# Mixed-tile hidden products reworked to row-major matmuls plus a transpose, with a new PSUM region, reused staging memory, and retimed loads and pipeline steps

A Trainium2 kernel in raw Bass, reviewed for correctness before it was run.

## The reference

~~~python
import numpy as np
import jax
import jax.numpy as jnp
def _softmax(x, axis=-1):
    return jax.nn.softmax(x, axis=axis)
def _gelu(x):
    return jax.nn.gelu(x, approximate=True)
def _silu(x):
    return jax.nn.silu(x)
def _sigmoid(x):
    return jax.nn.sigmoid(x)
def _layernorm(x, axis=-1, eps=1e-05):
    m = jnp.mean(x, axis=axis, keepdims=True)
    v = jnp.var(x, axis=axis, keepdims=True)
    return (x - m) / jnp.sqrt(v + eps)
def _scatter_add(tgt, idx, src, axis=0):
    return tgt.at[idx].add(src)
def _segment_sum(src, seg, n):
    return jax.ops.segment_sum(src, seg, n)
kernel_name = 'mk_flamingo_gated_d1_seqx_r4_9af99c'
def setup_inputs(seed: int=0):
    np.random.seed(seed)
    _w = jnp.asarray
    def _rec_inputs():
        import jax
        import jax.numpy as jnp
        _rk = jax.random.key(seed)
        x = -0.0003929 + 0.9999 * jax.random.normal(jax.random.fold_in(_rk, 1), (8, 256, 256), jnp.float32)
        _lenS = 256 - jax.random.randint(jax.random.fold_in(_rk, 7), (8,), 0, max(1, 256 // 4) + 1, jnp.int32)
        _lenS2 = 120 - jax.random.randint(jax.random.fold_in(_rk, 8), (8,), 0, max(1, 120 // 4) + 1, jnp.int32)
        _ctx_1024P = jax.random.normal(jax.random.fold_in(_rk, 11), (8, 16, 256), jnp.float32)
        _ctx_1024c = jax.random.dirichlet(jax.random.fold_in(_rk, 511), 0.3 * jnp.ones((16,), jnp.float32), (8, 120))
        _ctx_1024t = jnp.einsum('bsk,bkd->bsd', _ctx_1024c, _ctx_1024P)
        _ctx_1024t = _ctx_1024t * jax.lax.rsqrt(jnp.mean(jnp.square(_ctx_1024t)) + 1e-12) * 0.953939
        ctx_1024 = 2.81802e-05 + 1.00001 * (_ctx_1024t + 0.3 * jax.random.normal(jax.random.fold_in(_rk, 611), (8, 120, 256), jnp.float32))
        _g = jax.random.normal(jax.random.fold_in(_rk, 9001), (2, 1), jnp.float32)
        _g = jnp.sign(_g) * jnp.maximum(jnp.abs(_g), 1.0) + (_g == 0) * 1.0
        g_xattn = _g[0]
        g_ffn = _g[1]
        return (x, ctx_1024, g_xattn, g_ffn)
    x, ctx_1024, g_xattn, g_ffn = _rec_inputs()
    def _L0_xattn_setup():
        import jax, jax.numpy as jnp
        import numpy as np
        QUERY_DIM = 256
        HIDDEN_DIM = 256
        key = jax.random.key(seed)
        k1, k2, k3, k4 = jax.random.split(key, 4)
        query = jax.random.normal(k1, (8, 512, QUERY_DIM), dtype=jnp.float32)
        info = jax.random.normal(k2, (8, 512, HIDDEN_DIM), dtype=jnp.float32)
        bound = 1.0 / np.sqrt(QUERY_DIM)
        W = jax.random.uniform(k3, (HIDDEN_DIM, QUERY_DIM), jnp.float32, -bound, bound)
        b = jax.random.uniform(k4, (HIDDEN_DIM,), jnp.float32, -bound, bound)
        return {'query': query, 'info': info, 'W': W, 'b': b}
    _L0_xattn_all = _L0_xattn_setup()
    _L0_xattn_in = {k: v for k, v in _L0_xattn_all.items() if k in ('W', 'b')}
    del _L0_xattn_all
    def _L0_ffn_setup():
        import jax, jax.numpy as jnp
        import numpy as np
        N_HEADS = 4
        key = jax.random.key(seed)
        k1, k2, k3, k4 = jax.random.split(key, 4)
        dmodel, n_experts, expert_size = (256, 64, 128)
        B, S = (4, 512)
        x = jax.random.normal(k1, (B, S, dmodel), dtype=jnp.float32)
        expert_sel = jax.random.normal(k2, (n_experts, dmodel), dtype=jnp.float32) * dmodel ** (-0.5)
        keys = jax.random.normal(k3, (n_experts, dmodel, expert_size), dtype=jnp.float32) * dmodel ** (-0.5)
        values = jax.random.normal(k4, (n_experts, expert_size, dmodel), dtype=jnp.float32) * (n_experts * expert_size) ** (-0.5)
        return {'x': x, 'expert_sel': expert_sel, 'keys': keys, 'values': values}
    _L0_ffn_all = _L0_ffn_setup()
    _L0_ffn_in = {k: v for k, v in _L0_ffn_all.items() if k in ('expert_sel', 'keys', 'values')}
    del _L0_ffn_all
    return {'x': x, 'ctx_1024': ctx_1024, 'g_xattn': g_xattn, 'g_ffn': g_ffn, 'L0_xattn_W': _L0_xattn_in['W'], 'L0_xattn_b': _L0_xattn_in['b'], 'L0_ffn_expert_sel': _L0_ffn_in['expert_sel'], 'L0_ffn_keys': _L0_ffn_in['keys'], 'L0_ffn_values': _L0_ffn_in['values']}
def reference(x, ctx_1024, g_xattn, g_ffn, L0_xattn_W, L0_xattn_b, L0_ffn_expert_sel, L0_ffn_keys, L0_ffn_values):
    import jax
    import jax.numpy as jnp
    def _L0_xattn_ref(query, info, W, b):
        import jax, jax.numpy as jnp
        import numpy as np
        QUERY_DIM = 256
        HIDDEN_DIM = 256
        q = jnp.einsum('bsq,hq->bsh', query, W) + b
        scores = jax.nn.softmax(jnp.einsum('bsh,bmh->bsm', q, info), axis=-1)
        return jnp.einsum('bsm,bmh->bsh', scores, info)
    def _L0_ffn_ref(x, expert_sel, keys, values):
        import jax, jax.numpy as jnp
        import numpy as np
        N_HEADS = 4
        B, S, d = x.shape
        n_experts = keys.shape[0]
        xf = x.reshape(-1, d)
        N = xf.shape[0]
        logits = xf @ expert_sel.T
        sel = jax.nn.sigmoid(logits)
        sel_val, sel_idx = jax.lax.top_k(sel, N_HEADS)
        gates = jnp.zeros((N, n_experts), dtype=x.dtype)
        gates = gates.at[jnp.arange(N)[:, None], sel_idx].set(sel_val)
        h = jnp.einsum('nd,kde->nke', xf, keys)
        scores = jax.nn.relu(h) * gates[:, :, None]
        out = jnp.einsum('nke,kev->nv', scores, values)
        return out.reshape(B, S, -1)
    x = x + jnp.tanh(g_xattn[0]) * _L0_xattn_ref(_layernorm(x, axis=-1), ctx_1024, L0_xattn_W, L0_xattn_b)
    x = x + jnp.tanh(g_ffn[0]) * _L0_ffn_ref(_layernorm(x, axis=-1), L0_ffn_expert_sel, L0_ffn_keys, L0_ffn_values)
    return x
_drawn_inputs = setup_inputs
def setup_inputs(seed=0):
    import zlib
    import numpy as np
    out = dict(_drawn_inputs(seed))
    spreads = {}
    factors = {}
    for name, (base, spread) in spreads.items():
        noise = np.random.default_rng([zlib.crc32(name.encode()), seed]).standard_normal(out[name].shape)
        drawn = base * np.exp(spread * noise) if base else spread * noise
        out[name] = jnp.asarray(drawn.astype(out[name].dtype))
    for name, factor in factors.items():
        out[name] = (out[name] * factor).astype(out[name].dtype)
    return out
~~~

## The kernel before

This version passed the check below.

Parts that the change does not touch are left out, as marked.

~~~python
from contextlib import ExitStack
import concourse.bass as bass
from concourse import mybir
from concourse.bass import ds
F32 = mybir.dt.float32
BF16 = mybir.dt.bfloat16
I32 = mybir.dt.int32
U32 = mybir.dt.uint32
ALU = mybir.AluOpType
ACT = mybir.ActivationFunctionType
AX = mybir.AxisListType
P = 128
EPS = 1e-5
TABLES = "natural_log_exp_and_others"
class At:
    def __init__(self, offset, register=None, step=0):
        self.offset, self.register, self.step = offset, register, step
    def __add__(self, n):
        return At(self.offset + n, self.register, self.step)
    def __sub__(self, n):
        return self + -n
    @property
    def value(self):
        return self.offset if self.register is None else self.register * self.step + self.offset
    def div(self, n):
        return At(self.offset // n, self.register, self.step // n)
    def mod(self, n):
        return self.offset % n
def after(engine, semaphore, count, each=1):
    if not isinstance(count, At):
        count = At(count)
# ... lines 32 to 34 left out
def flamingo_block(nc, x, ctx, g_xattn, g_ffn, w_q, b_q, expert_sel, keys, values, out):
    B, S, D = x.shape
    M = ctx.shape[1]
    E = expert_sel.shape[0]
    F = keys.shape[2]
    K = 4
    N = B * S
    C = D // P
    T = N // P
    TB = S // P
    MS = M + E
    OS = D + E
    W = D + 1
    Q = 4
    H = P // Q
    PITCH = P + N
    NOWHERE = float(1 << 20)
    FR = 2
    FE = 16
    RB = 5
    R = 10
    ALONE = 40
    MIXED = "eeqeeqeeeqeeqeeqe" * 2
    GROUPS = 2
    TILES = ALONE + len(MIXED)
    QUADS = MIXED.count("q")
    GE, GQ = (MIXED.count(kind) // GROUPS for kind in "eq")
    V = 2
    REST = 25
    RING = 3
    PAIRS = R // 2
    UNITS = N * K // H - Q * Q
    SPARE = Q * (QUADS + REST * V)
    PAIR = 2 * M
    PT = 2 * TB
    ADDED = (1, 3, 6, 8, 10, 12, 14)
    LATE = 24
    FREE_KEYS, FREE_VALUES = 56, (50, 61)
    LATE_LOADS = 5
# ... lines 74 to 79 left out
    x_slots = nc.dram_tensor("x_slots", [E * PITCH, W], F32).ap()
    slot_blocks = x_slots.rearrange("(e b r) w -> e b (r w)", e=E, r=FR)
    y_rows = nc.dram_tensor("y_rows", [N * K, D], F32).ap()
    y_tiles = y_rows.rearrange("(t p k) d -> p t (k d)", p=P, k=K)
    with ExitStack() as stack:
        def sb(name, shape, dt=F32):
            return stack.enter_context(nc.sbuf_tensor(name, shape, dt))
        def sem(name):
            return stack.enter_context(nc.semaphore(name))
        bank = stack.enter_context(nc.psum_tensor("bank", [P, 8, 512], F32))
# ... lines 90 to 106 left out
        routing = sb("routing", [P, Q * C * F])
        keys_now = [shared[:, 2 * RING * P:2 * RING * P + Q * C * F].rearrange("p (a f) -> p a f", a=Q),
                    routing[:].rearrange("p (a f) -> p a f", a=Q)]
        values_now = sb("values_now", [P, 2, Q, D])
# ... lines 111 to 113 left out
        sel_sb = by_place[0:E]
        result_at = by_place[:, 0:TILES + REST * V].bitcast(U32)
        gate = by_place[:, D - T * K:D].rearrange("p (t k) -> p t k", t=T)
        sel_stats = sb("sel_stats", [E, 6])
# ... lines 118 to 122 left out
        gate_neg = sb("gate_neg", [P, 1])
        ident = sb("ident", [P, P])
        eps_col = sb("eps_col", [P, 1])
        ones_bf = sb("ones_bf", [P, P], BF16)
# ... lines 127 to 138 left out
        rstd1 = sb("rstd1", [P, T])
        xT = sb("xT", [P, 2 * RING, D])
        top_dot = sb("top_dot", [P, T])
        neg_max = sb("neg_max", [P, T])
        probs = sb("probs", [P, 2, M])
        row_sum = sb("row_sum", [P, T])
        inv_sum = sb("inv_sum", [P, T])
        probsT = sb("probsT", [M, 2, P])
        stats2 = sb("stats2", [P, T, 6])
        mv2 = sb("mv2", [P, T, 2])
        ln2 = sb("ln2", [P, T])
        rstd2 = sb("rstd2", [P, T])
        top = sb("top", [P, T, 8])
        top_at = sb("top_at", [P, 2, 8], U32)
        chosen = sb("chosen", [P, 4, K, E], BF16)
        picked = routing[:, 0:2 * K * E].rearrange("p (t k e) -> p t k e", t=2, k=K)
        own_dot, logit, odds, score = (
            routing[:, (K + n) * 2 * E:(K + n + 1) * 2 * E].rearrange("p (t e) -> p t e", t=2) for n in range(4))
        pos_i = sb("pos_i", [P, T * K], I32)
        on_diag = sb("on_diag", [E, E])
        end_at = sb("end_at", [E, 1])
        count_i = sb("count_i", [E, 2], I32)
        units_f = sb("units_f", [E, 1])
        units_bf = sb("units_bf", [E, 1], BF16)
        unit_end = sb("unit_end", [E, 1])
        unit_start = sb("unit_start", [E, 1])
        lead = sb("lead", [E, 1])
        done = sb("done", [E, UNITS])
        unit_of = sb("unit_of", [E, UNITS])
        row_f = sb("row_f", [1, UNITS])
        alone_rows = sb("alone_rows", [1, ALONE], I32)
        mixed_rows = sb("mixed_rows", [1, GROUPS, GE + Q * GQ], I32)
        expert_of = sb("expert_of", [1, SPARE], I32)
# ... lines 172 to 175 left out
        y_sb = rows[:, R:2 * R, 0:D]
        xgT = xT
        yg = keys_sb[:].rearrange("p (t a) f -> p t (a f)", t=T)
        diag = values_sb[:].rearrange("p e d -> p (e d)")[:, 0:len(ADDED) * K * P].rearrange(
            "p (t k n) -> p t k n", t=len(ADDED), k=K)
        pX, pPT, pO, rank_ps = bank[:, 0, 0:D], bank[0:M, 5, 0:P], bank[:, 6, 0:OS], bank[:, 4, 0:E]
        pS, pStat = bank[:, 2, 0:MS], bank[0:2, 3, 0:PT * P]
        ctx_ps = bank[:, 7, 0:C * PAIR]
        pBias, pCS = bank[0:2, 1, 0:PAIR], bank[0:M, 1, 256:256 + 2 * E]
        pSel, pBq = bank[:, 1, 256:256 + C * E], bank[:, 1, 0:C]
        def pT(i): return bank[:, i, :]
        def pH(i): return bank[:, (3, 6, 7)[i], 0:2 * P]
        def pY(i): return bank[:, 4 + i, :]
        def pSum(i): return bank[:, 6 + i, 0:D]
        end_ps, total_ps = bank[0:E, 5, 2 * UNITS:2 * UNITS + 1], bank[0:1, 5, 2 * UNITS + 4:2 * UNITS + 5]
        lead_ps, expert_ps = (bank[0:1, 5, n * UNITS:(n + 1) * UNITS] for n in (0, 1))
        ctx_in = [sem(f"ctx_in{i}") for i in range(B // 2)]
        x_in = [sem(f"x_in{i}") for i in range(B)]
        wq_in, bq_in, sel_in, g_in, weights_in = (sem(f"{n}_in") for n in ("wq", "bq", "sel", "g", "weights"))
        ident_ok, ident_zero, ones_ok, consts_ok, g_exp, g_own, tanh_ok = (
            sem(n) for n in ("ident_ok", "ident_zero", "ones_ok", "consts_ok", "g_exp", "g_own", "tanh_ok"))
        sel_own, sel_ok, sel_T, selT_ok, bq_T, wsum_ok, bq_ok = (
            sem(n) for n in ("sel_own", "sel_ok", "sel_T", "selT_ok", "bq_T", "wsum_ok", "bq_ok"))
        c_T, c_Tc, c_M, c_Mc, c_B, c_Bc, c_S, c_Sc = (
            sem(f"c_{n}") for n in ("T", "Tc", "M", "Mc", "B", "Bc", "S", "Sc"))
        a_stats, a_var, a_ln, a_std, a_rstd, a_st, a_stc = (
            sem(f"a_{n}") for n in ("stats", "var", "ln", "std", "rstd", "st", "stc"))
        a_T, a_Tc, a_S, a_dot, a_max, a_exp, a_PT, a_PTc, a_inv, a_O, a_x2 = (
            sem(f"a_{n}") for n in ("T", "Tc", "S", "dot", "max", "exp", "PT", "PTc", "inv", "O", "x2"))
        b_own, b_u, b_stats, b_var, b_ln, b_rstd, b_odds, b_score, b_top, b_at, b_hot = (
            sem(f"b_{n}") for n in ("own", "u", "stats", "var", "ln", "rstd", "odds", "score", "top", "at", "hot"))
        p_R, p_picked, p_pos, p_row, p_rows = (sem(f"p_{n}") for n in ("R", "picked", "pos", "row", "rows"))
        scattered = [sem(f"scattered{i}") for i in range(RB)]
        padding_ok, padded, late_in = sem("padding_ok"), sem("padded"), sem("late_in")
        r_count, r_own, r_first, r_units, r_end, r_unit, r_block, r_table, gates_ok = (
            sem(n) for n in ("r_count", "r_own", "r_first", "r_units", "r_end", "r_unit", "r_block", "r_table",
                             "gates_ok"))
        xg_in, first_in = [sem(f"xg_in{i}") for i in range(PAIRS)], sem("first_in")
        e_T, e_Tc, e_H, e_h, e_Y, e_y, e_at, e_keys, e_values = (
            sem(f"e_{n}") for n in ("T", "Tc", "H", "h", "Y", "y", "at", "keys", "values"))
        y_out = [sem(f"y_out{i}") for i in range(PAIRS)]
        yg_in = [sem(f"yg_in{i}") for i in range(4)]
        experts_done, diag_ok, y_sum, y_added, y_mixed, out_done = (
            sem(n) for n in ("experts_done", "diag_ok", "y_sum", "y_added", "y_mixed", "out_done"))
        CONSTS = 11
        TABLE = 4
        block = stack.enter_context(nc.Block())
        def live(t):
            return 0 <= t < T
        own_tiles = [t for t in range(T) if t not in ADDED]
        ALONE_LAST = 3
        mixed_groups = [own_tiles[n:n + 2] for n in range(0, len(own_tiles) - ALONE_LAST, 2)]
# ... lines 228 to 235 left out
        CONTEXT_T = {1: 1, 4: 2, 8: 3}
        CONTEXT_M = {0: 1, 2: 2, 5: 3, 9: 4}
        CONTEXT_BS = {1: 1, 3: 2, 6: 3, 10: 4}
        STAT_T = {1: 1, 3: 2, 6: 3, 10: 4}
        def ahead(t):
            return 0 <= t < 2
        def placed_in(s):
            return [t for t in (s - 3, s - 2) if live(t) and ahead(t) == (t == s - 2)]
        def kind_of(t):
            return "e" if t < ALONE else MIXED[t - ALONE] if t < TILES else "q"
        def expert_at(t):
            return sum(kind_of(s) == "e" for s in range(t))
        def quad_at(t):
            return sum(kind_of(s) == "q" for s in range(t))
        quad_tiles = [t for t in range(TILES) if kind_of(t) == "q"]
        def slots_in(p):
            def landed(pair):
                return sum(16 if kind_of(t) == "e" else 16 * Q for t in (2 * pair, 2 * pair + 1) if t)
            return At(sum(landed(n) for n in range(p.mod(PAIRS), p.offset + 1, PAIRS)), p.register, 2 * 16 * Q)
        def rows_by(p):
            return min(2 * p + 2, p + 3, TILES // 2) if p >= 0 else 1
        def hidden_by(p):
            return min(p + 1 + (p > 1), TILES // 2)
        def parts_of(p):
            return [slice(0, 1), slice(1, 2)] if p == 0 else [slice(0, 2)]
        def place_of(part, ring, last=RING - 1):
            return last if part.start else ring
        def begun(by, p):
            return range(by(p - 1) if p or by is rows_by else 0, by(p))
        def rest_used(eng):
            eng.wait_ge(r_table, TABLE)
            return nc.values_load_multi_w_load_instructions(
                used_i[0:1, 1:2], engines=[eng.engine], min_val=0, max_val=REST * V,
                skip_runtime_bounds_check_because="it follows from a sum over experts of ceil((count - P) / H)")[1][0]
        def block_experts(eng, quad, quads):
            experts = nc.values_load_multi_w_load_instructions(
                expert_of[0:1, ds((quad.value) * Q, Q * quads)], engines=[eng.engine], min_val=0, max_val=E - 1,
                skip_runtime_bounds_check_because="they are sums over one expert's number at most")[1]
            return [experts[Q * n:Q * n + Q] for n in range(quads)]
        def rest_turns(eng, turn, used):
            with eng.If(used > 0):
                with eng.Fori(0, REST // PAIRS) as i:
                    for n in range(PAIRS):
                        with eng.If(used > i * R + n * V):
                            turn(At(TILES // 2 + n, i, PAIRS), At(QUADS + n * V, i, R))
        @block.sync
        def _(sp):
            def context_in(n):
                b = slice(2 * n, 2 * n + 2)
                sp.dma_start(ctx_sb[:, b, 0:D], ctx[b].rearrange("b m d -> m b d")).then_inc(ctx_in[n], 16)
            def tokens_in(b):
                sp.dma_start(xs[:, TB * b:TB * (b + 1), :].rearrange("p s d -> p (s d)"),
                             x_batches[:, b, :]).then_inc(x_in[b], 16)
            context_in(0)
            tokens_in(0)
            sp.dma_start(wq_sb, w_q.rearrange("(c p) q -> p c q", p=P)).then_inc(wq_in, 16)
            tokens_in(1)
            for n in range(1, B // 2):
# ... lines 294 to 298 left out
            def weights(n):
                sp.dma_start(keys_sb[:, n * C:(n + 8) * C, :], k_src[:, n * C:(n + 8) * C, :]).then_inc(weights_in, 16)
                sp.dma_start(values_sb[:, n:n + 8, :], v_src[:, n:n + 8, :]).then_inc(weights_in, 16)
            for n in range(0, E - LATE, 8):
                weights(n)
            def late_keys_in(first, last):
                sp.dma_start(keys_sb[:, first * C:last * C, :], k_src[:, first * C:last * C, :]).then_inc(late_in, 16)
            def late_values_in(first, last):
                sp.dma_start(values_sb[:, first:last, :], v_src[:, first:last, :]).then_inc(late_in, 16)
            sp.wait_ge(padding_ok, 2)
            for e in range(0, E, FE):
                sp.dma_start(slot_blocks[e:e + FE, 0:P // FR, :].rearrange("e b w -> b e w"),
                             padding[P // 4:P - P // 4].rearrange("b (e w) -> b e w", e=1).broadcast_to([P // FR, FE, FR * W])
                             ).then_inc(padded, 16)
            def rows_at(table, count):
                return nc.values_load_multi_w_load_instructions(
                    table, engines=[sp.engine], min_val=0, max_val=E * PITCH - P,
                    skip_runtime_bounds_check_because="they are slots of the expert or the padding in front")[1]
            def buffer_free(p):
                after(sp, e_h, p - PAIRS + 1, 2)
            def load_last(t, first):
                sp.dma_start(xg[:, t % R, :], x_slots[ds(first, P), :]).then_inc(xg_in[t % R // 2] if t else first_in, 16)
            def load_blocks(t, firsts):
                for a, first in enumerate(firsts):
                    sp.dma_start(xg[a * H:(a + 1) * H, t % R, :], x_slots[ds(first, H), :]).then_inc(xg_in[t % R // 2], 16)
            def turn_alone(first, at_rows=None):
                at_rows = at_rows or rows_at(alone_rows[0:1, first:first + R], R)
                for u in range(R):
                    if u % 2 == 0:
                        buffer_free(At((first + u) // 2))
                    load_last(first + u, at_rows[u])
            def group_mixed(n):
                at_rows = rows_at(mixed_rows[0:1, n, :], GE + Q * GQ)
                e, q = 0, GE
                each = len(MIXED) // GROUPS
                for t in range(ALONE + n * each, ALONE + (n + 1) * each):
                    if t % 2 == 0:
                        buffer_free(At(t // 2))
                    if kind_of(t) == "e":
                        load_last(t, at_rows[e])
                        e += 1
                    else:
                        load_blocks(t, at_rows[q:q + Q])
                        q += Q
            late_keys_in(FREE_KEYS, E)
            late_values_in(*FREE_VALUES)
            sp.wait_ge(a_S, T)
            late_keys_in(E - LATE, FREE_KEYS)
            sp.wait_ge(a_O, T)
            sp.wait_ge(padded, 16 * E // FE)
            sp.wait_ge(r_first, 1)
            first_rows = rows_at(alone_rows[0:1, 0:R], R)
            for n in range(RB):
                sp.wait_ge(scattered[n], 16 * K * len(range(n, T, RB)))
            turn_alone(0, first_rows)
            late_values_in(E - LATE, FREE_VALUES[0])
            late_values_in(FREE_VALUES[1], E)
            for first in range(R, ALONE, R):
                turn_alone(first)
            sp.wait_ge(r_first, 2)
            sp.wait_ge(r_table, 1)
            for n in range(GROUPS):
                group_mixed(n)
            used = rest_used(sp)
            def turn(p, quad):
                at_rows = rows_at(rest_rows[0:1, ds(((quad - QUADS).value) * Q, Q * V)], Q * V)
                buffer_free(p)
                for u in range(V):
                    load_blocks(p.offset * 2 + u, at_rows[Q * u:Q * u + Q])
            rest_turns(sp, turn, used)
            def written(p):
                sp.wait_ge(y_out[p % PAIRS], 2 * 16 * len(range(p % PAIRS, p + 1, PAIRS)))
            for p in range(TILES // 2 - PAIRS, TILES // 2):
                written(p)
            with sp.If(used > 0):
                for n in range(REST):
                    with sp.If(used > n * V):
                        written(TILES // 2 + n)
            sp.wait_ge(gates_ok, 1)
            for t in range(T):
                after(sp, yg_in[t % 4], t // 4, 16)
                sp.dma_start(yg[:, t, :], y_tiles[:, t, :]).then_inc(yg_in[t % 4], 16)
            sp.wait_ge(out_done, 16 * (B + 1))
        @block.gpsimd
        def _(pool):
            pool.memset(ident[:], 0.0).then_inc(ident_zero, 1)
            pool.wait_ge(ident_zero, 1)
            pool.affine_select(out=ident[:], in_=ident[:], compare_op=ALU.not_equal, fill=1.0, base=0,
                               pattern=[[-1, P]], channel_multiplier=1).then_inc(ident_ok, 1)
            pool.memset(eps_col[:], EPS).then_inc(consts_ok, 1)
# ... lines 389 to 417 left out
            def scatter_results(p):
                for t in (2 * p, 2 * p + 1):
                    if p == 0 or t % 2 == 0:
                        pool.wait_ge(e_y, t + 1 if p == 0 else 2 * (p + 1))
                    pool.indirect_dma_start(
                        y_rows, bass.IndirectOffsetOnAxis(ap=result_at[:, t:t + 1], axis=0), y_sb[:, t % R, :], None,
                        bounds_check=last_result, oob_is_err=False).then_inc(y_out[p % PAIRS], 16)
            for p in range(TILES // 2):
                scatter_results(p)
# ... lines 427 to 431 left out
        def _(pe):
# ... lines 433 to 493 left out
            pe.wait_ge(bq_in, 16)
            pe.transpose(pBq, bq_rows[:], ident[0:C, 0:C]).then_inc(bq_T, 1)
            pe.wait_ge(sel_ok, 1)
            pe.wait_ge(bq_ok, 1)
# ... lines 498 to 541 left out
            for s in range(T + 3):
# ... lines 543 to 546 left out
                if live(t):
                    pe.wait_ge(a_exp, t + 1)
                    pe.transpose(pPT, probs[:, t % 2, :], ident[:]).then_inc(a_PT, 1)
                    if s == 1:
                        context_B(CONTEXT_BS[s])
# ... lines 552 to 559 left out
                t = s - 1
                if live(t) and not ahead(t):
                    attended(t)
                if live(s + 1):
# ... lines 564 to 581 left out
            pe.wait_ge(weights_in, 16 * 2 * (E - LATE) // 8)
            def slots_T(p, ring, part=slice(0, 2)):
                if part.start == 0 and part.stop == 1:
                    pe.wait_ge(first_in, 16)
                else:
                    after(pe, xg_in[p.mod(PAIRS)], slots_in(p))
                for u in range(part.start, part.stop):
                    for c in range(C):
                        mm = pe.transpose(pT(place_of(part, ring))[:, u * D + c * P:u * D + (c + 1) * P],
                                          xg[:, 2 * p.mod(PAIRS) + u, c * P:(c + 1) * P], ident[:])
                mm.then_inc(e_T, part.stop - part.start)
            def hidden(u, ring, expert, place):
                for c in range(C):
                    mm = pe.matmul(pH(place)[:, u * P:(u + 1) * P], keys_sb[:, expert * C + c, :],
                                   xgT[:, 2 * ring + u, c * P:(c + 1) * P], start=c == 0, stop=c == C - 1)
                return mm
            def hidden_quad(u, ring, quad):
                after(pe, e_keys, quad + 1, Q)
                for a in range(Q):
                    for c in range(C):
                        at = c * P + a * H
                        mm = pe.matmul(pH(ring)[:, u * P + a * H:u * P + (a + 1) * H],
                                       keys_now[quad.mod(2)][:, a, c * F:(c + 1) * F],
                                       xgT[:, 2 * ring + u, at:at + H], start=c == 0, stop=c == C - 1)
                return mm
            def result(u, ring, bank_of, expert):
                return pe.matmul(pY(bank_of)[:, u * D:(u + 1) * D], hidT[:, 2 * ring + u, :], values_sb[:, expert, :],
                                 start=True, stop=True)
            def result_quad(u, ring, bank_of, quad):
                after(pe, e_values, quad + 1, Q)
                for a in range(Q):
                    mm = pe.matmul(pY(bank_of)[a * H:(a + 1) * H, u * D:(u + 1) * D],
                                   hidT[:, 2 * ring + u, a * H:(a + 1) * H], values_now[:, quad.mod(2), a, :],
                                   start=True, stop=True, tile_position=(0, a * H))
                return mm
            pe.wait_ge(c_Mc, len(units))
            pe.wait_ge(r_table, TABLE)
            pe.wait_ge(scattered[(T - 1) % RB], 16 * K * len(range((T - 1) % RB, T, RB)))
            for n in range(4):
                pe.matmul(bank[:, 7, 0:D], ident[:], values_sb[:, 0, :], start=True, stop=True)
            def hidden_rows(n, part):
                if n == ALONE // 2:
                    pe.wait_ge(late_in, 16 * LATE_LOADS)
                pe.wait_ge(e_Tc, 2 * n + part.stop)
                for u in range(part.start, part.stop):
                    t = 2 * n + u
                    mm = (hidden(u, n % RING, expert_at(t), place_of(part, n % RING)) if kind_of(t) == "e" else
                          hidden_quad(u, n % RING, At(quad_at(t))))
                mm.then_inc(e_H, part.stop - part.start)
            def results(p, part):
                pe.wait_ge(e_h, 2 * p + part.stop)
                after(pe, e_y, 2 * (p - 1) if p > 1 else 2 * p)
                for u in range(part.start, part.stop):
                    t = 2 * p + u
                    mm = (result(u, p % RING, place_of(part, p % 2, 1), expert_at(t)) if kind_of(t) == "e" else
                          result_quad(u, p % RING, p % 2, At(quad_at(t))))
                mm.then_inc(e_Y, part.stop - part.start)
            for part in parts_of(0):
                slots_T(At(0), 0, part)
            for p in range(TILES // 2):
                for n in begun(hidden_by, p):
                    for part in parts_of(n):
                        hidden_rows(n, part)
                for n in begun(rows_by, p):
                    slots_T(At(n), n % RING)
                for part in parts_of(p):
                    results(p, part)
            used = rest_used(pe)
            def turn(p, quad):
                slots_T(p, 0)
                after(pe, e_Tc, p + 1, 2)
                for u in range(V):
                    mm = hidden_quad(u, 0, quad + u)
                mm.then_inc(e_H, 2)
                after(pe, e_h, p + 1, 2)
                for u in range(V):
                    mm = result_quad(u, 0, 0, quad + u)
                mm.then_inc(e_Y, 2)
            rest_turns(pe, turn, used)
            pe.transpose(bank[0:M, 0, 0:P], ident[:, 0:M], ident[:]).then_inc(experts_done, 1)
            for n, t in enumerate(ADDED):
                pe.wait_ge(diag_ok, n + 1)
                pe.wait_ge(yg_in[t % 4], 16 * (t // 4 + 1))
                after(pe, y_added, n - 1)
                pe.matmul(pSum(n % 2), ident[:], xs[:, t, :], start=True, stop=False)
                for k in range(K):
                    mm = pe.matmul(pSum(n % 2), diag[:, n, k, :], yg[:, t, k * D:(k + 1) * D],
# ... lines 669 to 671 left out
        def _(act):
# ... lines 673 to 677 left out
            def context_T(n):
                act.wait_ge(c_T, n + 1)
                after(act, c_B, n + 1 if n else 0)
                after(act, c_S, n + 1 if n else 0)
                act.copy(ctxT.rearrange("p c m -> p (c m)"), ctx_ps).then_inc(c_Tc, 1)
            def context_M(n):
                first, last = units[n]
                act.wait_ge(c_M, n + 1)
                act.copy(m_sb[:, :, first:last, 0:M],
                         ctx_ps.rearrange("p (c b m) -> p c b m", c=C, b=2)[:, :, first % 2:first % 2 + last - first, :]
                         ).then_inc(c_Mc, 1)
            def context_B(n):
                first, last = units[n]
                act.wait_ge(c_B, n + 1)
                after(act, c_S, n + 1 if n else 0)
                act.copy(bias_sb[:, first * M:last * M], pBias[:, 0:(last - first) * M]).then_inc(c_Bc, 1)
            def context_S(n):
                first, last = units[n]
# ... lines 696 to 711 left out
            def x_T(t):
                act.wait_ge(a_T, t + 1)
                act.copy(xT[:, t % 2, :], pX).then_inc(a_Tc, 1)
            context_T(0)
            act.wait_ge(bq_T, 1)
            act.copy(col_sb[:, :, 1:2], pBq.rearrange("p (c a) -> p c a", a=1)).then_inc(bq_ok, 1)
            act.wait_ge(sel_T, 1)
            act.copy(m_sb[:, :, 0:2, M:MS],
# ... lines 720 to 747 left out
            for s in range(T + 3):
                t = s - 2
                if live(t):
                    if ahead(t):
                        row_copies(t)
                    else:
                        chances(t)
                if s - 1 in CONTEXT_BS:
# ... lines 756 to 769 left out
                t = s - 2
                if live(t) and not ahead(t):
                    row_copies(t)
                t = s
                if live(t):
                    act.wait_ge(a_max, t + 1)
                    act.activation(probs[:, t % 2, :], pS[:, 0:M], ACT.Exp, bias=neg_max[:, t:t + 1],
                                   scale=rstd1[:, t:t + 1], accum_out=row_sum[:, t:t + 1]).then_inc(a_exp, 1)
                    act.copy(own_dot[:, t % 2, :], pS[:, M:MS]).then_inc(b_own, 1)
                if live(s + 1):
                    x_T(s + 1)
# ... lines 781 to 786 left out
                if s in STAT_T and STAT_T[s] > 1:
                    deviation(STAT_T[s])
                t = s - 1
                if live(t) and not ahead(t):
                    deviation_behind(t)
            def rows_out(p, ring, part=slice(0, 2)):
                if part.stop == 1:
                    act.wait_ge(e_T, 1)
                else:
                    after(act, e_T, p + 1, 2)
                act.copy(xgT[:, 2 * ring + part.start:2 * ring + part.stop, :].rearrange("p u d -> p (u d)"),
                         pT(place_of(part, ring))[:, part.start * D:part.stop * D]).then_inc(e_Tc, part.stop - part.start)
            def results_out(p, bank_of, part=slice(0, 2)):
                if part.stop == 1:
                    act.wait_ge(e_Y, 1)
                else:
                    after(act, e_Y, p + 1, 2)
                after(act, y_out[p.mod(PAIRS)], p.div(PAIRS), 2 * 16)
                n = 2 * p.mod(PAIRS)
                act.copy(y_sb[:, n + part.start:n + part.stop, :],
                         pY(place_of(part, bank_of, 1))[:, part.start * D:part.stop * D].rearrange("p (u d) -> p u d", d=D)
                         ).then_inc(e_y, part.stop - part.start)
            for part in parts_of(0):
                rows_out(At(0), 0, part)
            for p in range(TILES // 2):
                for n in begun(rows_by, p):
                    rows_out(At(n), n % RING)
                for part in parts_of(p):
                    results_out(At(p), p % 2, part)
            used = rest_used(act)
            def turn(p, quad):
                rows_out(p, 0)
                results_out(p, 0)
            rest_turns(act, turn, used)
            for b in range(B):
                for t in range(TB * b, TB * (b + 1)):
                    if t in ADDED:
                        act.wait_ge(y_sum, ADDED.index(t) + 1)
                        act.copy(xs[:, t, :], pSum(ADDED.index(t) % 2)).then_inc(y_added, 1)
                for part in ([slice(0, TB)] if b < B - 1 else [slice(0, 1), slice(1, TB)]):
                    tiles = range(TB * b + part.start, TB * b + part.stop)
                    for t in tiles:
                        if t in ADDED:
                            act.wait_ge(y_added, ADDED.index(t) + 1)
                        else:
                            act.wait_ge(y_mixed, mixed_at[t])
                    act.dma_start(out_tiles[:, b, part, :], xs[:, tiles.start:tiles.stop, :]).then_inc(out_done, 16)
        @block.vector
        def _(dve):
# ... lines 836 to 967 left out
            dve.wait_ge(r_count, 1)
            dve.tensor_scalar(alone_rows[:], rank_ps[0:1, 0:ALONE], float(-P), None, ALU.add).then_inc(r_first, 1)
            dve.tensor_scalar(mixed_rows[:, :, 0:GE], rank_ps[0:1, ALONE:E].rearrange("p (n u) -> p n u", u=GE),
                              float(-P), None, ALU.add).then_inc(r_first, 1)
# ... lines 972 to 996 left out
            own(dve.reciprocal(gate, top[:, :, 0:K]),
                dve.tensor_scalar(gate_neg[:], gate_tanh[:, 1:2], -1.0, None, ALU.mult))
            def relu(p, ring, part=slice(0, 2)):
                if part.stop == 1:
                    dve.wait_ge(e_H, 1)
                else:
                    after(dve, e_H, p + 1, 2)
                dve.tensor_scalar(hidT[:, 2 * ring + part.start:2 * ring + part.stop, :].rearrange("p u n -> p (u n)"),
                                  pH(place_of(part, ring))[:, part.start * P:part.stop * P], 0.0, None,
                                  ALU.max).then_inc(e_h, part.stop - part.start)
            def keep_places(p, part=slice(0, 2)):
                if part.stop == 1:
# ... lines 1009 to 1012 left out
                dve.tensor_copy(result_at[:, ds(p.value * 2 + part.start, each)].rearrange("p (u a) -> p u a", a=1),
                                xg[:, n:n + each, D:W]).then_inc(e_at, each)
            def keys_out(quad, experts):
                for a, expert in enumerate(experts):
                    dve.tensor_copy(keys_now[quad.mod(2)][:, a, :],
                                    keys_sb[:, ds(expert * C, C), :].rearrange("p c f -> p (c f)")).then_inc(e_keys, 1)
            def values_out(quad, experts):
                for a, expert in enumerate(experts):
                    dve.tensor_copy(values_now[:, quad.mod(2), a, :],
                                    values_sb[:, ds(expert, 1), :].rearrange("p a n -> p (a n)")).then_inc(e_values, 1)
            experts = []
            for p in range(TILES // 2):
# ... lines 1025 to 1038 left out
                for quad, t in enumerate(quad_tiles):
                    if t // 2 == p + 4:
                        keys_out(At(quad), experts[quad])
                    if t // 2 == p + 2:
                        if quad >= 2:
                            dve.wait_ge(e_Y, quad_tiles[quad - 2] // 2 * 2 + 2)
                        values_out(At(quad), experts[quad])
            used = rest_used(dve)
            def turn(p, quad):
                experts = block_experts(dve, quad, V)
                keep_places(p)
# ... lines 1050 to 1063 left out
            def combine(parts):
                n = mixed[0]
                for k in range(K):
                    for u, (t, at) in enumerate(parts):
                        after(dve, y_mixed, n + len(parts) * (k - 1) + u + 1)
                        dve.scalar_tensor_tensor(
                            out=xs[:, t, at], in0=yg[:, t, k * D + at.start:k * D + at.stop],
                            scalar=gate[:, t, k:k + 1], in1=xs[:, t, at], op0=ALU.mult, op1=ALU.add).then_inc(y_mixed, 1)
                mixed[0] = n + len(parts) * K
            mixed = [0]
# ... lines 1074 to 1077 left out
_INS = ["x", "ctx_1024", "g_xattn", "g_ffn", "L0_xattn_W", "L0_xattn_b", "L0_ffn_expert_sel",
        "L0_ffn_keys", "L0_ffn_values"]
def kernel(**inputs):
# ... lines 1081 to 1085 left out
    for name in _INS:
        a = np.ascontiguousarray(inputs[name])
        arrays[f"in_{name}"] = a
        args.append(nc.dram_tensor(f"in_{name}", a.shape, mybir.dt.from_np(a.dtype), kind="ExternalInput").ap())
    out = nc.dram_tensor("out", arrays["in_x"].shape, F32, kind="ExternalOutput").ap()
# ... lines 1091 to 1093 left out
~~~

## The change

For a quad tile of `MIXED`, the hidden product is now formed with the slots on partitions. Four 32-row blocks go to four column tiles of the PE array, ScalarE copies the result to SBUF, and one PE transpose puts it in the layout that `relu` expects. The staging buffer `quad_out` reuses `chosen`, which is finished after routing, and the new PSUM area `pQ` uses free columns of the hidden banks. Slot buffers are released as soon as the transposes and `keep_places` have read them, twenty first rows are fetched at once, and the early pipeline steps are reordered so that results leave sooner.

~~~diff
--- before.py
+++ after.py
@@ -150,8 +150,9 @@
         rstd2 = sb("rstd2", [P, T])
         top = sb("top", [P, T, 8])
         top_at = sb("top_at", [P, 2, 8], U32)
         chosen = sb("chosen", [P, 4, K, E], BF16)
+        quad_out = chosen[:].rearrange("p t k e -> p (t k e)").bitcast(F32).rearrange("p (n f) -> p n f", f=F)
         picked = routing[:, 0:2 * K * E].rearrange("p (t k e) -> p t k e", t=2, k=K)
         own_dot, logit, odds, score = (
             routing[:, (K + n) * 2 * E:(K + n + 1) * 2 * E].rearrange("p (t e) -> p t e", t=2) for n in range(4))
         pos_i = sb("pos_i", [P, T * K], I32)
@@ -185,8 +186,9 @@
         pSel, pBq = bank[:, 1, 256:256 + C * E], bank[:, 1, 0:C]
         def pT(i): return bank[:, i, :]
         def pH(i): return bank[:, (3, 6, 7)[i], 0:2 * P]
         def pY(i): return bank[:, 4 + i, :]
+        def pQ(i): return bank[:, (3, 6, 7)[i], 2 * P:2 * P + F]
         def pSum(i): return bank[:, 6 + i, 0:D]
         end_ps, total_ps = bank[0:E, 5, 2 * UNITS:2 * UNITS + 1], bank[0:1, 5, 2 * UNITS + 4:2 * UNITS + 5]
         lead_ps, expert_ps = (bank[0:1, 5, n * UNITS:(n + 1) * UNITS] for n in (0, 1))
         ctx_in = [sem(f"ctx_in{i}") for i in range(B // 2)]
@@ -209,8 +211,9 @@
         padding_ok, padded, late_in = sem("padding_ok"), sem("padded"), sem("late_in")
         r_count, r_own, r_first, r_units, r_end, r_unit, r_block, r_table, gates_ok = (
             sem(n) for n in ("r_count", "r_own", "r_first", "r_units", "r_end", "r_unit", "r_block", "r_table",
                              "gates_ok"))
+        e_Q, e_Qc = sem("e_Q"), sem("e_Qc")
         xg_in, first_in = [sem(f"xg_in{i}") for i in range(PAIRS)], sem("first_in")
         e_T, e_Tc, e_H, e_h, e_Y, e_y, e_at, e_keys, e_values = (
             sem(f"e_{n}") for n in ("T", "Tc", "H", "h", "Y", "y", "at", "keys", "values"))
         y_out = [sem(f"y_out{i}") for i in range(PAIRS)]
@@ -247,22 +250,25 @@
             return sum(kind_of(s) == "e" for s in range(t))
         def quad_at(t):
             return sum(kind_of(s) == "q" for s in range(t))
         quad_tiles = [t for t in range(TILES) if kind_of(t) == "q"]
+        assert all(t // 2 < u // 2 for t, u in zip(quad_tiles, quad_tiles[1:]))
         def slots_in(p):
             def landed(pair):
                 return sum(16 if kind_of(t) == "e" else 16 * Q for t in (2 * pair, 2 * pair + 1) if t)
             return At(sum(landed(n) for n in range(p.mod(PAIRS), p.offset + 1, PAIRS)), p.register, 2 * 16 * Q)
         def rows_by(p):
-            return min(2 * p + 2, p + 3, TILES // 2) if p >= 0 else 1
+            return min(p + 2 + (p > 1), TILES // 2)
         def hidden_by(p):
-            return min(p + 1 + (p > 1), TILES // 2)
+            return min(p + 1 + (p > 2), TILES // 2)
         def parts_of(p):
             return [slice(0, 1), slice(1, 2)] if p == 0 else [slice(0, 2)]
         def place_of(part, ring, last=RING - 1):
             return last if part.start else ring
         def begun(by, p):
             return range(by(p - 1) if p or by is rows_by else 0, by(p))
+        def quads_of(p):
+            return [(u, 2 * p + u) for u in range(2) if kind_of(2 * p + u) == "q"]
         def rest_used(eng):
             eng.wait_ge(r_table, TABLE)
             return nc.values_load_multi_w_load_instructions(
                 used_i[0:1, 1:2], engines=[eng.engine], min_val=0, max_val=REST * V,
@@ -314,9 +320,10 @@
                 return nc.values_load_multi_w_load_instructions(
                     table, engines=[sp.engine], min_val=0, max_val=E * PITCH - P,
                     skip_runtime_bounds_check_because="they are slots of the expert or the padding in front")[1]
             def buffer_free(p):
-                after(sp, e_h, p - PAIRS + 1, 2)
+                after(sp, e_T, p - PAIRS + 1, 2)
+                after(sp, e_at, p - PAIRS + 1, 2)
             def load_last(t, first):
                 sp.dma_start(xg[:, t % R, :], x_slots[ds(first, P), :]).then_inc(xg_in[t % R // 2] if t else first_in, 16)
             def load_blocks(t, firsts):
                 for a, first in enumerate(firsts):
@@ -346,15 +353,16 @@
             late_keys_in(E - LATE, FREE_KEYS)
             sp.wait_ge(a_O, T)
             sp.wait_ge(padded, 16 * E // FE)
             sp.wait_ge(r_first, 1)
-            first_rows = rows_at(alone_rows[0:1, 0:R], R)
+            first_rows = rows_at(alone_rows[0:1, 0:2 * R], 2 * R)
             for n in range(RB):
                 sp.wait_ge(scattered[n], 16 * K * len(range(n, T, RB)))
-            turn_alone(0, first_rows)
+            for first in range(0, 2 * R, R):
+                turn_alone(first, first_rows[first:first + R])
             late_values_in(E - LATE, FREE_VALUES[0])
             late_values_in(FREE_VALUES[1], E)
-            for first in range(R, ALONE, R):
+            for first in range(2 * R, ALONE, R):
                 turn_alone(first)
             sp.wait_ge(r_first, 2)
             sp.wait_ge(r_table, 1)
             for n in range(GROUPS):
@@ -603,8 +611,20 @@
                         mm = pe.matmul(pH(ring)[:, u * P + a * H:u * P + (a + 1) * H],
                                        keys_now[quad.mod(2)][:, a, c * F:(c + 1) * F],
                                        xgT[:, 2 * ring + u, at:at + H], start=c == 0, stop=c == C - 1)
                 return mm
+            def quad_rows(u, ring, quad):
+                after(pe, e_keys, quad + 1, Q)
+                for c in range(C):
+                    for a in range(Q):
+                        at = c * P + a * H
+                        mm = pe.matmul(pQ(ring)[a * H:(a + 1) * H, :], xgT[:, 2 * ring + u, at:at + H],
+                                       keys_now[quad.mod(2)][:, a, c * F:(c + 1) * F], start=c == 0, stop=c == C - 1,
+                                       tile_position=(0, a * H))
+                mm.then_inc(e_Q, 1)
+            def quad_turned(u, ring, quad):
+                after(pe, e_Qc, quad + 1)
+                return pe.transpose(pH(ring)[:, u * P:(u + 1) * P], quad_out[:, quad.mod(2), :], ident[:])
             def result(u, ring, bank_of, expert):
                 return pe.matmul(pY(bank_of)[:, u * D:(u + 1) * D], hidT[:, 2 * ring + u, :], values_sb[:, expert, :],
                                  start=True, stop=True)
             def result_quad(u, ring, bank_of, quad):
@@ -622,13 +642,19 @@
             def hidden_rows(n, part):
                 if n == ALONE // 2:
                     pe.wait_ge(late_in, 16 * LATE_LOADS)
                 pe.wait_ge(e_Tc, 2 * n + part.stop)
+                for u, t in quads_of(n):
+                    quad_rows(u, n % RING, At(quad_at(t)))
                 for u in range(part.start, part.stop):
                     t = 2 * n + u
-                    mm = (hidden(u, n % RING, expert_at(t), place_of(part, n % RING)) if kind_of(t) == "e" else
-                          hidden_quad(u, n % RING, At(quad_at(t))))
-                mm.then_inc(e_H, part.stop - part.start)
+                    if kind_of(t) == "e":
+                        mm = hidden(u, n % RING, expert_at(t), place_of(part, n % RING))
+                if not quads_of(n):
+                    mm.then_inc(e_H, part.stop - part.start)
+            def quads_turned(n):
+                for u, t in quads_of(n):
+                    quad_turned(u, n % RING, At(quad_at(t))).then_inc(e_H, 2)
             def results(p, part):
                 pe.wait_ge(e_h, 2 * p + part.stop)
                 after(pe, e_y, 2 * (p - 1) if p > 1 else 2 * p)
                 for u in range(part.start, part.stop):
@@ -643,8 +669,10 @@
                     for part in parts_of(n):
                         hidden_rows(n, part)
                 for n in begun(rows_by, p):
                     slots_T(At(n), n % RING)
+                for n in begun(hidden_by, p):
+                    quads_turned(n)
                 for part in parts_of(p):
                     results(p, part)
             used = rest_used(pe)
             def turn(p, quad):
@@ -795,8 +823,11 @@
                 else:
                     after(act, e_T, p + 1, 2)
                 act.copy(xgT[:, 2 * ring + part.start:2 * ring + part.stop, :].rearrange("p u d -> p (u d)"),
                          pT(place_of(part, ring))[:, part.start * D:part.stop * D]).then_inc(e_Tc, part.stop - part.start)
+            def quad_rows_out(quad, ring):
+                after(act, e_Q, quad + 1)
+                act.copy(quad_out[:, quad.mod(2), :], pQ(ring)).then_inc(e_Qc, 1)
             def results_out(p, bank_of, part=slice(0, 2)):
                 if part.stop == 1:
                     act.wait_ge(e_Y, 1)
                 else:
@@ -808,12 +839,18 @@
                          ).then_inc(e_y, part.stop - part.start)
             for part in parts_of(0):
                 rows_out(At(0), 0, part)
             for p in range(TILES // 2):
-                for n in begun(rows_by, p):
+                for n in begun(hidden_by, p):
+                    for u, t in quads_of(n):
+                        quad_rows_out(At(quad_at(t)), n % RING)
+                rows_of = list(begun(rows_by, p))
+                for n in rows_of[:1]:
                     rows_out(At(n), n % RING)
                 for part in parts_of(p):
                     results_out(At(p), p % 2, part)
+                for n in rows_of[1:]:
+                    rows_out(At(n), n % RING)
             used = rest_used(act)
             def turn(p, quad):
                 rows_out(p, 0)
                 results_out(p, 0)
~~~

## The check

The check is the build for the chip, then a run in the instruction-level simulator with its race detector on. The run must end, and the outputs must be finite and agree with the reference within bounds. The ways it can end:

A. it passes
B. a data race: two accesses to the same memory (SBUF, PSUM or DRAM) that nothing orders, a PSUM bank conflict among them
C. a semaphore race: a wait that different increments can meet, or an increment or clear that is not ordered with a wait and can change what the wait sees
D. deadlock or hang: instructions wait on each other for ever, whether the build finds the cycle, the simulator stops, or the run times out
E. NaN or inf turns up in an output or on the way
F. wrong values: finite, but they differ from the reference by more than the check allows
G. a read of memory that was never written or still holds another tile's data, or an access out of bounds
H. the build refuses the kernel: no space, an operand or instruction that the hardware rules do not allow, or a check of the builder such as low-precision accumulation
I. the chip stops the program with an error

## The review, before the run

**Geometry.** MIXED gives 10 quads. They are tiles 42, 45, 49, 52, 55, 59, 62, 66, 69 and 72, in pairs 21, 22, 24, 26, 27, 29, 31, 33, 34 and 36. The new assertion holds. Every quad pair holds one "q" and one "e" tile.

**PSUM banks (least trusted).** `pQ(i)` is `bank[:, (3, 6, 7)[i], 2 * P:2 * P + F]` and `pH(i)` is columns 0:256 of that same bank. In `hidden_rows(n)`, PE runs `quad_rows`, whose last matmul does `mm.then_inc(e_Q, 1)`. PE then goes straight on to `hidden(...)` for the "e" tile, writing `pH(n % RING)`.

ScalarE needs only `after(act, e_Q, quad + 1)` before `act.copy(quad_out[:, quad.mod(2), :], pQ(ring))`. Nothing orders that read with the two `hidden` matmuls. For pair 21 both are in bank 3: PE writes columns 128:256 or 0:128 on all partitions while ScalarE reads columns 256:384 on all partitions.

The bytes are disjoint, but the Trainium skill's PSUM page says a TensorE write and a ScalarE read in one bank and quadrant collide even at disjoint columns. The wait on `e_Qc` sits in `quad_turned`, after `hidden`, so it does not protect against those two `hidden` matmuls.

The overlap is likely in time too. ScalarE's previous work is `results_out(p - 1)`, released before `quad_rows` starts, so it is probably already waiting on `e_Q`.

The older code avoids this pattern. `place_of` sends the second part of pair 0 to another bank, and `context_B` waits for `c_S` before reading `pBias`, which shares bank 1 with `pCS`.

**Accumulation.** `quad_rows` keeps four groups open, one per 32-partition quadrant, since output rows are `a * H:(a + 1) * H`. A start in one quadrant leaves the others alone. Both c passes end before `hidden` clears the bank's bits, and clearing bits keeps data. Safe.

**Layout.** The row form gives [slot, F], and the transpose gives [F, slot] at `u * P`, as `hidden_quad` did. Safe.

**`quad_out`.** 4·4·64 bf16 values are 512 fp32, so n = 4 and two slots are used. Reuse for quad+2 follows its `quad_rows`, which PE issues after the earlier `quad_turned`. Visible routing work on DVE and PE precedes `e_keys` and `e_Q`, so `chosen` should be free. The widening bitcast is a small build risk.

**`e_H` counts.** A pair without a quad adds 2 (1 + 1 for pair 0). A quad pair adds 2 once, at its only transpose. `relu` still sees 2(p + 1).

**`keys_now`.** Quads two apart are 3 or 4 pairs apart. `keys_out` runs at step pair − 4, where the relu of the following pair should already imply the old read is done. That loop is partly hidden, but its timing for late steps is unchanged.

**`xg` reuse.** `buffer_free` now waits for `e_T` and `e_at` of pair p − 5, covering the visible readers, PE and `keep_places`. Both also consume `xg_in`, so its count cannot run ahead of a waiter. The rest turns add 2 to each as well.

**Schedule and rings.** `rows_by` starts {1}, {2}, {3, 4}, {5}; `hidden_by` starts {0}, {1}, {2}, {3, 4}, {5}. `hidden_rows(4)` at step 3 needs `rows_out(4)`, issued by ScalarE after `results_out(2)`, which needs only PE step 2. Later, `quad_rows_out` comes first in ScalarE's step, PE issues `slots_T` before `quads_turned`, and `results` follows. No cycle. Ring-3 reuse of `pT`, `xgT`, `pH` and `hidT` holds.

**Loads.** Twenty registers are fewer than the 32 in `group_mixed`. The last two late value loads now follow pair 9, and PE waits for them only at pair 20.

**Numerics.** fp32 throughout, with the same sum over c.

Every suspicion closes except the shared bank.

A 20%, B 68%, C 2%, D 3%, E 1%, F 2%, G 1%, H 3%, I 0%.

Forecast: B.

## The result

The version failed with a data race.

~~~text
PsumBankConflict: PSUM bank conflict (core 0): Activation READ(bank) and the earlier PE WRITE(bank) both use PSUM bank 3, partitions 0-31, and nothing orders them: the earlier instruction is PE instruction #561 and engine Activation is only synchronized with PE instructions through #559. Two engines may not access one 2048-byte PSUM bank within the same 32-partition quadrant at the same time, reads included and whether or not their bytes overlap (here partitions 0-127 on PE and 0-127 on Activation): the bank is one single-ported RAM per partition and the hardware does not arbitrate. On trn2 the NEFF runs to completion and NRT reports TRAINIUM_NC_ERROR_TYPE_PSUM_COLLISION (NRT_EXEC_COMPLETED_WITH_ERR, code 1004), a colliding read can return corrupted data and a colliding Activation or DVE write is mostly dropped; measured for every pairing of a PE write, an Activation read or write and a DVE read or write in one block, clean across quadrants and across banks. Order the two with a semaphore wait, or put them on different banks. (neuron-cc's scheduler fences such pairs, in a pass concourse does not run; Tile serializes the accesses to each PSUM bank.)
Prior Instruction I-2686 :  PE Matmult out=[dt.float32@bank_set+1664:[[4096, 128], [1, 128]]] in=[dt.float32@xT_set+384:[[1536, 128], [1, 128]], dt.float32@keys_sb_set+10880:[[16384, 128], [1, 128]]] start_tensor_calc=False stop_tensor_calc=True tile_size=(128, 128) tile_position=(0, 0) 
Current Instruction I-3896 : ACT TensorCopy wait:S[e_Q]>=1 out=[dt.float32@chosen_set:[[512, 128], [1, 128]]] in=[dt.float32@bank_set+1792:[[4096, 128], [1, 128]]]  update:S[e_Qc]++1
~~~

## The repair

A later version passed the same check. Against the failing version:

~~~diff
--- before.py
+++ after.py
@@ -181,19 +181,19 @@
             "p (t k n) -> p t k n", t=len(ADDED), k=K)
         pX, pPT, pO, rank_ps = bank[:, 0, 0:D], bank[0:M, 5, 0:P], bank[:, 6, 0:OS], bank[:, 4, 0:E]
         pS, pStat = bank[:, 2, 0:MS], bank[0:2, 3, 0:PT * P]
         ctx_ps = bank[:, 7, 0:C * PAIR]
         pBias, pCS = bank[0:2, 1, 0:PAIR], bank[0:M, 1, 256:256 + 2 * E]
         pSel, pBq = bank[:, 1, 256:256 + C * E], bank[:, 1, 0:C]
         def pT(i): return bank[:, i, :]
         def pH(i): return bank[:, (3, 6, 7)[i], 0:2 * P]
         def pY(i): return bank[:, 4 + i, :]
-        def pQ(i): return bank[:, (3, 6, 7)[i], 2 * P:2 * P + F]
+        def pQ(i): return bank[:, (6, 7, 3)[i], 2 * P:2 * P + F]
         def pSum(i): return bank[:, 6 + i, 0:D]
         end_ps, total_ps = bank[0:E, 5, 2 * UNITS:2 * UNITS + 1], bank[0:1, 5, 2 * UNITS + 4:2 * UNITS + 5]
         lead_ps, expert_ps = (bank[0:1, 5, n * UNITS:(n + 1) * UNITS] for n in (0, 1))
         ctx_in = [sem(f"ctx_in{i}") for i in range(B // 2)]
         x_in = [sem(f"x_in{i}") for i in range(B)]
         wq_in, bq_in, sel_in, g_in, weights_in = (sem(f"{n}_in") for n in ("wq", "bq", "sel", "g", "weights"))
         ident_ok, ident_zero, ones_ok, consts_ok, g_exp, g_own, tanh_ok = (
             sem(n) for n in ("ident_ok", "ident_zero", "ones_ok", "consts_ok", "g_exp", "g_own", "tanh_ok"))
         sel_own, sel_ok, sel_T, selT_ok, bq_T, wsum_ok, bq_ok = (
~~~

## Why

The fault lies in three places that only meet in the new pipeline step. `pQ(i)` is `bank[:, (3, 6, 7)[i], 2 * P:2 * P + F]`, which is the bank of `pH(i)` at higher columns. `hidden_rows` runs `quad_rows`, whose last matmul does `mm.then_inc(e_Q, 1)`, and PE then goes on to `hidden(...)` for the "e" tile of the pair. `quad_rows_out` waits only with `after(act, e_Q, quad + 1)` before it copies `pQ(ring)`.

The operands identify the pair. `S[e_Q]>=1` is quad 0, which is tile 42: pair 21, u = 0, ring 21 % 3 = 0. ScalarE reads `bank_set+1792`, which is 3·512 + 256, so it reads `pQ(0)` in bank 3, columns 256:384.

PE writes `bank_set+1664`, which is 3·512 + 128, so it writes `pH(0)`, columns 128:256, the u = 1 half. `keys_sb_set+10880` is 85·128, and 85 = 42·2 + 1, so it is expert 42 with c = 1. `expert_at(43)` is 40 plus the two "e" entries before it, which is 42. `xT_set+384` is slot 1 with c = 1. The write is therefore the second `hidden` matmul of tile 43.

The counts agree. The wait covers PE through #559, which fits the last `quad_rows` matmul. The two `hidden` matmuls then fall on #560 and #561, and the tool names #561. The wait on `e_Qc` stands in `quad_turned`, which PE reaches after `hidden` and `slots_T`, so it cannot order this pair.

The code has the same order for each of the ten quad pairs. The report shows only the first one.

The repair is one line: `pQ(i)` becomes `bank[:, (6, 7, 3)[i], 2 * P:2 * P + F]`. Ring 0 now stages in bank 6 while the "e" tile writes bank 3, so the concurrent accesses use different banks. The repair adds no semaphore, and PE can still overlap with the copy. It is a cure if every other user of the borrowed bank is ordered, and the visible code says so for a quad pair n:

- The borrowed bank is `pH` of pairs n − 2 and n + 1.
- Pair n − 2: `results(n - 2)` waits for `e_h` of that pair, so its `relu` has read the bank. PE issues this at step n − 2, before `quad_rows` for n at step n − 1.
- Pair n + 1: PE writes it at step n, after `quads_turned(n)` has waited for `e_Qc`, so ScalarE's read is over.
- Between `e_Q` and that wait PE writes only `pH` of pair n and at most one `pT`, in banks 0 to 2. `pY` uses banks 4 and 5.

The direction of the rotation matters. The other one, (7, 3, 6), would borrow the bank of pair n − 1. Its `relu` need not have finished when `quad_rows` for n starts, because `results(n - 1)` comes later in that step. That variant was not run.

The repair leaves the rest of the change as it was: `buffer_free` with `e_T` and `e_at`, the twenty first rows, `rows_by` and `hidden_by`, `quad_out` over `chosen`, and the `e_H` counts. The repaired version passes, so none of them caused this failure. The evidence does not settle how far the two accesses would overlap in time on hardware.

## On a chip

Yes, whenever the two accesses overlap in time. The Trainium skill's page "PSUM — Partial Sum Buffer" says that a TensorE write and a ScalarE read in one bank and quadrant raise a collision error even at disjoint columns, that the run ends with status 1004, and that the read mostly returns wrong data, which here would go into `quad_out` and on into the hidden values. That the two really overlap on the chip was not run.

## The review in hindsight

The review named the fault and the letter. The deciding step was to list what PE issues after `mm.then_inc(e_Q, 1)` and before its wait on `e_Qc`, and to compare banks instead of bytes: "Nothing orders that read with the two `hidden` matmuls." It also saw that the `e_Qc` wait comes too late to order the two `hidden` matmuls. The tool's report has the pair, bank and reader columns that the review gave.

One detail was left open that the code settles. The review wrote "PE writes columns 128:256 or 0:128", yet tile 42 has u = 0, so the "e" tile is 43 and the columns are 128:256. The choice does not affect the outcome.

One supporting remark is broader than its line. The review said `context_B` waits for `c_S`, but the line reads `after(act, c_S, n + 1 if n else 0)`, so it asks for a count of 0 in the first unit. The forecast did not depend on it.

## What to carry to other kernels

When a new PSUM region is placed in the free columns of a bank already in use, check it by bank and 32-partition quadrant, as the Trainium skill's PSUM page asks; disjoint columns prove nothing. For each semaphore that releases a reader, list every matmul the producer issues between that increment and its next wait on the reader, and see whether any writes the same bank. When moving the region to another bank of a ring, check its earlier and later users too: here the bank of pairs n − 2 and n + 1 was ordered already, while that of pair n − 1 would not have been.
